# A change to a kernel

A Trainium2 kernel in raw Bass. Each change is traced through the code before it is run; then its result is given, and at the end why.

## The inputs

From the reference program:

~~~python
kernel_name = 'mk_flamingo_gated_d2_seqx_r4_fb84e5'
~~~

The reference program's inputs, by name, type and shape:

~~~text
x: float32 [16, 100, 512]
ctx_512: float32 [16, 361, 128]
g_xattn: float32 [2]
g_ffn: float32 [2]
L0_xattn_Wq: float32 [2048, 512]
L0_xattn_w_kc_q: float32 [16, 128, 384]
L0_xattn_w_kc_kv: float32 [16, 128, 128]
L0_xattn_W_qr: float32 [16, 384, 64]
L0_xattn_W_kr: float32 [16, 128, 64]
L0_xattn_Wo: float32 [512, 2048]
L0_ffn_w_gate: float32 [2048, 512]
L0_ffn_w_up: float32 [2048, 512]
L0_ffn_w_down: float32 [512, 2048]
L1_xattn_Wq: float32 [512, 512]
L1_xattn_Wkv_expand: float32 [1024, 128]
L1_xattn_Wout: float32 [512, 512]
L1_ffn_Wr: float32 [512, 7]
L1_ffn_br: float32 [7]
L1_ffn_gate_bias: float32 [7]
L1_ffn_Wup: float32 [7, 512, 512]
L1_ffn_bup: float32 [7, 512]
L1_ffn_Wgate: float32 [7, 512, 512]
L1_ffn_bgate: float32 [7, 512]
L1_ffn_Wdown: float32 [7, 512, 512]
L1_ffn_bdown: float32 [7, 512]
L1_ffn_Wsu: float32 [512, 512]
L1_ffn_bsu: float32 [512]
L1_ffn_Wsg: float32 [512, 512]
L1_ffn_bsg: float32 [512]
L1_ffn_Wsd: float32 [512, 512]
L1_ffn_bsd: float32 [512]
~~~

## The kernel

This version passes the check below. Parts that the changes do not touch are left out, as marked.

~~~python
from contextlib import ExitStack
import concourse.bass as bass
from concourse import mybir
from concourse.alu_op_type import AluOpType as ALU
F32 = mybir.dt.float32
F32R = mybir.dt.float32r
BF16 = mybir.dt.bfloat16
I32 = mybir.dt.int32
ACT = mybir.ActivationFunctionType
AX = mybir.AxisListType
B, S, D = 16, 100, 512
L, DC = 361, 128
LE = L + L % 2
KC = D // 128
EPS = 1e-5
H0, DK, CQ, R = 16, 128, 384, 64
PAIRS = H0 // 2
CB = CQ // 128
# ... lines 19 to 21 left out
NT = 400
# ... lines 23 to 32 left out
        self.ident = self.sbuf("identity", [128, 128])
# ... lines 34 to 41 left out
        self.ps = ctx.enter_context(nc.psum_tensor("banks", [128, 8, 512], F32))
    def sbuf(self, name, shape, dt=F32, ctx=None):
        return (ctx or self.ctx).enter_context(self.nc.sbuf_tensor(name, shape, dt))
    def sem(self, name):
        s = self.nc.alloc_semaphore(name)
        self.stage_sems.append(s)
        return s
# ... lines 49 to 86 left out
    nc, ps = core.nc, core.ps
# ... lines 88 to 91 left out
        def sb(name, shape, dt=F32):
            return core.sbuf(tag + name, shape, dt, own)
        def sem(name):
            return core.sem(tag + name)
# ... lines 96 to 106 left out
        rank = sb("q_rank", [2 * R, NT])
# ... lines 108 to 123 left out
        turn, kept, kv_roped = sem("turn"), sem("kept"), sem("kv_roped")
# ... lines 125 to 241 left out
        b_psum, b_done = sem("qbig_psum"), sem("qbig_roped")
# ... lines 243 to 358 left out
                def turn_probs(n, j):
                    pe.wait_ge(s_norm, n * ITEMS + j + 1)
                    if j >= 1:
                        pe.wait_ge(t_out, n * ITEMS + j)
                    for c in range(LCN):
                        mm = pe.transpose(ps[0:LC, T_BANK, c * S:(c + 1) * S],
                                          prob[:, j % 4, c * LC:(c + 1) * LC], core.ident[0:S, 0:S])
                    mm.then_inc(t_psum, 1)
# ... lines 367 to 441 left out
                def high(n, u):
                    act.wait_ge(a_psum, n * UNITS + u + 1)
                    if u >= 2:
                        act.wait_ge(b_psum, (n * UNITS + u - 1) * CB)
                    act.copy(qh[:, u % 2, :], ps[:, u % 2, 0:NT]).then_inc(a_high, 1)
# ... lines 447 to 507 left out
                def low(n, u):
                    dve.wait_ge(a_high, n * UNITS + u + 1)
                    dve.tensor_tensor(ql[:, u % 2, :], ps[:, u % 2, 0:NT], qh[:, u % 2, :].bitcast(F32),
                                      ALU.subtract).then_inc(a_low, 1)
# ... lines 512 to 593 left out
def quantised_ffn(core, w_ffn):
    nc, ps = core.nc, core.ps
    tag = "qf_"
    GATE, UP, DOWN = range(3)
    with ExitStack() as own:
        def sb(name, shape, dt=F32):
            return core.sbuf(tag + name, shape, dt, own)
        def sem(name):
            return core.sem(tag + name)
# ... lines 603 to 631 left out
        with nc.Block() as block:
# ... lines 633 to 654 left out
            def _(act):
# ... lines 656 to 667 left out
                def x_round(g):
                    act.wait_ge(n_small, 2 * g + 2)
                    for k in range(XG):
                        t = g * XG + k
                        act.activation(xn[g % 2][:, k, :], xn[g % 2][:, k, :], ACT.Identity,
                                       bias=rnd[0:S, 0:1], scale=xinv[:, t:t + 1]).then_inc(n_mul, 1)
# ... lines 674 to 776 left out
        with nc.Block() as block:
            @block.tensor
            def _(pe):
# ... lines 780 to 789 left out
                def turn(t, par, first=False):
                    pe.wait_ge(h_q, t + 1)
                    for half in range(2):
                        if not first:
                            pe.wait_ge(t_out, t * 2 + half - 1)
                        for k in range(IC // 2):
                            i = half * (IC // 2) + k
                            mm = pe.transpose(pst(half)[:, k, :], hq[:, par, i * 128:(i + 1) * 128],
                                              identb[0:S, 0:S])
                        mm.then_inc(t_psum, 1)
# ... lines 800 to 818 left out
            def _(act):
                def own_scale(t, par):
                    act.copy(gs[:, par:par + 1], gscale[:, bass.ds(t, 1)]).then_inc(gs_ready, 1)
                def widen(t, par, c):
                    act.wait_ge(gs_ready, t + 1)
                    act.wait_ge(g_psum, t * NC + c + 1)
                    act.activation(h[:, par, c * 512:(c + 1) * 512], ps[0:S, c % 2, :], ACT.Silu,
                                   scale=gs[:, par:par + 1]).then_inc(g_out, 1)
                def turn(t, par):
                    for half in range(2):
                        act.wait_ge(t_psum, t * 2 + half + 1)
                        act.copy(hqt[:, par, half * (IC // 2):(half + 1) * (IC // 2), :], pst(half)).then_inc(t_out, 1)
# ... lines 831 to 872 left out
                def add(t, par):
                    dve.wait_ge(o_psum, t + 1)
                    x = core.x[:, bass.ds(t, 1), :].rearrange("p t d -> p (t d)")
                    dve.scalar_tensor_tensor(out=x, in0=ps[0:S, 6 + par, :], scalar=oscale[:, par:par + 1],
                                             in1=x, op0=ALU.mult, op1=ALU.add).then_inc(o_add, 1)
# ... lines 878 to 890 left out
HD = D // H1
# ... lines 892 to 895 left out
def causal_attention(core, ctx_in, w_att):
    nc, ps = core.nc, core.ps
    tag = "ca_"
    with ExitStack() as own:
        def sb(name, shape, dt=F32):
            return core.sbuf(tag + name, shape, dt, own)
        def sem(name):
            return core.sem(tag + name)
# ... lines 904 to 960 left out
        with nc.Block() as block:
            @block.tensor
            def _(pe):
# ... lines 964 to 975 left out
                def turn(g, j):
                    pe.wait_ge(s_norm, g * ITEMS + j + 1)
                    if j >= 2:
                        pe.wait_ge(t_out, g * ITEMS + j - 1)
                    for h in range(HPB):
                        mm = pe.transpose(ps[0:S, 2 + j % 2, h * S:(h + 1) * S], p[:, j % 4, h, :],
                                          core.ident[0:S, 0:S])
                    mm.then_inc(t_psum, 1)
# ... lines 984 to 1056 left out
            def _(act):
# ... lines 1058 to 1067 left out
                def queries(g, c):
                    act.wait_ge(q_psum, g * KC + c + 1)
                    act.activation(qt[:, c].rearrange("p b s -> p (b s)"), ps[:, 4 + c % 2, 0:NT], ACT.Copy,
                                   scale=float(HD) ** -0.5).then_inc(q_out, 1)
                with act.Fori(0, B // GB) as g:
# ... lines 1073 to 1086 left out
                    for s in range(SLOTS):
# ... lines 1088 to 1095 left out
                        if s < ITEMS:
                            act.wait_ge(s_max, g * ITEMS + s + 1)
                            for h in range(HPB):
                                act.activation(p[:, s % 4, h, :], p[:, s % 4, h, :], ACT.Exp,
                                               bias=mx[:, s % 4, h:h + 1]).then_inc(s_exp, 1)
# ... lines 1101 to 1116 left out
            def _(dve):
                with dve.Fori(0, B // GB) as g:
                    for t in range(GB):
# ... lines 1120 to 1127 left out
                        if t >= 1:
                            dve.wait_ge(x_high, g * GB + t)
                            dve.tensor_tensor(xtl[:, :, (t - 1) * S:t * S],
                                              ps[:, 2 + (t - 1) % 2, 0:KC * S].rearrange("p (k s) -> p k s", k=KC),
                                              xth[:, :, (t - 1) * S:t * S].bitcast(F32), ALU.subtract).then_inc(x_low, 1)
                    dve.wait_ge(x_high, g * GB + GB)
                    dve.tensor_tensor(xtl[:, :, (GB - 1) * S:],
                                      ps[:, 2 + (GB - 1) % 2, 0:KC * S].rearrange("p (k s) -> p k s", k=KC),
                                      xth[:, :, (GB - 1) * S:].bitcast(F32), ALU.subtract).then_inc(x_low, 1)
                    for s in range(SLOTS):
# ... lines 1138 to 1157 left out
                        if s >= PV_AT and (s - PV_AT) % KC == 0:
                            b = (s - PV_AT) // KC
                            dve.wait_ge(m_high, g * GB + b + 1)
                            dve.scalar_tensor_tensor(out=ol[:, b % 2].rearrange("p c s -> p (c s)"),
                                                     in0=ps[:, 5, 0:KC * S], scalar=core.gates[:, 1:2],
                                                     in1=oh[:, b % 2].rearrange("p c s -> p (c s)").bitcast(F32),
                                                     op0=ALU.mult, op1=ALU.subtract).then_inc(m_low, 1)
# ... lines 1165 to 1169 left out
E = 7
EA = E + 1
MATS = 3
UP, GATE, DOWN = range(MATS)
BT = 128
BN = 2 * BT
N_TOK = B * S
ROWS = N_TOK + BT
SH_TILES = -(-N_TOK // BT)
SH = -(-SH_TILES // 2)
RB = E + (2 * N_TOK - E) // BN
# ... lines 1181 to 1186 stand in the diff
    return 2 * j if j < SH else SH_TILES + 2 * (j - SH)
def version_of(j):
    return max(0, j - SH + 1)
def first_block(v):
    return v + SH - 1 if v else 0
def expert_ffn(core, w_exp, b_exp, b_down, w_router, b_router, order, tokens, out):
    nc, ps = core.nc, core.ps
# ... lines 1194 to 1196 left out
    with ExitStack() as own:
        def sb(name, shape, dt=F32):
            return core.sbuf(tag + name, shape, dt, own)
        def sem(name):
            return core.sem(tag + name)
        raw = sb("raw_weights", [128, MATS, KC * D])
        wh, wl = sb("weights_high", [128, MATS, KC * D], F32R), sb("weights_low", [128, MATS, KC * D], F32R)
        xn = sb("xn", [S, 4, D])
        xth, xtl = sb("xn_t_high", [128, 2, KC, S], F32R), sb("xn_t_low", [128, 2, KC, S], F32R)
        xg = sb("block_rows", [128, 2, 2, D])
        xbh, xbl = sb("block_t_high", [128, 2, KC, BN], F32R), sb("block_t_low", [128, 2, KC, BN], F32R)
        uh, ul = sb("u_high", [128, KC, BN], F32R), sb("u_low", [128, KC, BN], F32R)
        gh, gl = sb("g_high", [128, KC, BN], F32R), sb("g_low", [128, KC, BN], F32R)
        sg, gm = sb("silu_gate", [128, 2, BN]), sb("g", [128, KC, BN])
# ... lines 1211 to 1219 stand in the diff
        seq = sb("order", [128, E + RB])
        logit, biased = sb("logits", [S, B, E]), sb("biased", [S, B, E])
        one, two, hit = sb("first", [S, B, E]), sb("second", [S, B, E]), sb("hit", [S, B, E])
        both, earlier = sb("chosen", [S, B, E]), sb("earlier_in_tile", [S, B, E])
        top = sb("top", [S, B])
        before, ones = sb("before", [S, S]), sb("ones", [S, 128])
# ... lines 1226 to 1232 left out
        entry = sb("entry", [S, B, 2, 2], I32)
        tab = sb("slots", [128, RT, 2], I32)
        ns = NormSems(core, tag)
# ... lines 1236 to 1241 stand in the diff
        rows_pad, out_pad, tab_pad = sem("rows_pad"), sem("out_pad"), sem("table_pad")
        step_done, d_exp, r_exp = sem("router_step"), sem("less_max"), sem("router_exp")
        chosen, ranked, moved = sem("chosen"), sem("ranked"), sem("rank_moved")
        pg_done, pg_t, pg_out, b_psum, b_add = sem("probs"), sem("probs_turned"), sem("probs_t_out"), sem("bias_psum"), sem("bias_added")
        out_init, entries, filed, tab_in = sem("out_init"), sem("entries"), sem("table_filed"), sem("table_in")
# ... lines 1247 to 1249 left out
        t_psum, xb_high, xb_low = sem("block_turned"), sem("block_high"), sem("block_low")
        u_psum, u_high, u_low = sem("u_psum"), sem("u_high"), sem("u_low")
        g_psum, g_silu, g_mul, g_high, g_low = sem("g_psum"), sem("g_silu"), sem("g_mul"), sem("g_high"), sem("g_low")
        d_psum = sem("down_psum")
        y_act, y_dve = sem("y_first"), sem("y_second")
# ... lines 1255 to 1262 stand in the diff
            return ps[:, 2:4, :].rearrange("p b (k n) -> p (b k) n", k=2)[:, :, 0:n]
        def mat(w, m):
            return w[:, m, :].rearrange("p (k d) -> p k d", k=KC)
        def bias_of(j, m, c):
            v = version_of(j)
            return bsel[:, v, m * KC + c:m * KC + c + 1]
        def scale_of(tile):
            if tile < SH_TILES:
                return core.gates[:, 3:4]
            return tab[:, tile - SH_TILES, 1:2].bitcast(F32)
        def rows_in(j):
            if j < SH:
                return xg_in[j % 2], 16 * (j // 2 + 1)
            return xr_in[j % 2], 32 * len(range(SH + (SH + j) % 2, j + 1, 2))
        def slot_uses(tile):
            return 16 * (tile // YS + 1)
        def y_wait(eng, tile):
            if tile >= YS:
                eng.wait_ge(y_added[tile % YS], slot_uses(tile - YS))
        def second_tiles(j):
# ... lines 1283 to 1289 stand in the diff
                def load(e, m):
                    sp.dma_start(raw[:, m, :], w_exp[e, m]).then_inc(w_in[m], 16)
                def rows_of(j):
                    n = tiles_of(j)
                    last = min(B - 1, (BN * j + BT * n - 1) // S)
                    for k in range(4):
                        sp.wait_ge(rows_out[k], 16 * len(range(k, last + 1, 4)))
                    if BN * j + BT * n > N_TOK:
                        sp.wait_ge(rows_pad, 16)
                    if j >= 2:
                        sp.wait_ge(t_psum, j - 1)
# ... lines 1301 to 1311 stand in the diff
                sp.dma_start(rows[N_TOK:ROWS, :], zero[:]).then_inc(rows_pad, 16)
                sp.dma_start(out[N_TOK:ROWS, :], zero[:]).then_inc(out_pad, 16)
                sp.dma_start(table.rearrange("(p j) c -> p (j c)", p=BT), tab[:].rearrange("p j c -> p (j c)")).then_inc(tab_pad, 16)
                for t in range(B):
                    sp.wait_ge(normed, t + 1)
                    sp.dma_start(rows[t * S:(t + 1) * S, :], xn[:, t % 4, :]).then_inc(rows_out[t % 4], 16)
                    if t == 5:
                        rows_of(0)
# ... lines 1320 to 1323 left out
                for g in range(4):
                    sp.wait_ge(b_add, 4 * g + 4)
                    sp.dma_start(out[4 * g * S:(4 * g + 4) * S, :].rearrange("(t s) d -> s t d", t=4),
                                 core.x[:, 4 * g:4 * g + 4, :]).then_inc(out_init, 16)
                rows_of(4)
                sp.wait_ge(owners, 2)
                for v in range(1, RB + 1):
                    e = sp.value_load(owner_i[0:1, v - 1:v], min_val=0, max_val=E - 1)
                    for m in range(MATS):
                        sp.wait_ge(w_low[m], v)
# ... lines 1334 to 1342 stand in the diff
                    j = first_block(v)
                    act.wait_ge(w_in[m], (v + 1) * 16)
                    if v and m == UP:
                        act.wait_ge(u_psum, j * KC)
                    elif v and m == GATE:
                        act.wait_ge(g_psum, j * KC)
                    elif v:
                        act.wait_ge(d_psum, first_tile(j))
                    act.copy(wh[:, m, :], raw[:, m, :]).then_inc(w_high[m], 1)
                def row_norm(t):
# ... lines 1353 to 1355 left out
                    act.activation(xn[:, t % 4, :], core.x[:, t, :], ACT.Identity, bias=core.nmr[:, t:t + 1],
                                   scale=core.rstd[:, t:t + 1]).then_inc(normed, 1)
                def block_high(j):
                    act.wait_ge(t_psum, j + 1)
                    act.copy(xbh[:, j % 2, :, 0:width(j)], turnb(width(j))).then_inc(xb_high, 1)
                def up_high(j):
                    n = width(j)
# ... lines 1363 to 1371 stand in the diff
                            if j * KC + c >= 2:
                                act.wait_ge(g_mul, j * KC + c - 1)
                            act.activation(sg[:, c % 2, 0:n], gateb(c, n), ACT.Silu, bias=bias_of(j, GATE, c)).then_inc(g_silu, 1)
# ... lines 1375 to 1385 stand in the diff
                row_norm(1)
                for t in range(B):
# ... lines 1388 to 1391 left out
                        act.wait_ge(x_free, t - 1)
                    act.copy(xth[:, t % 2], ps[:, t % 2, 0:KC * S].rearrange("p (k s) -> p k s", k=KC)).then_inc(x_high, 1)
# ... lines 1394 to 1423 stand in the diff
                def step(ins):
                    done[0] += 1
                    ins.then_inc(step_done, 1)
                    dve.wait_ge(step_done, done[0])
                def low(v, m):
                    dve.wait_ge(w_high[m], v + 1)
                    dve.tensor_tensor(wl[:, m, :], raw[:, m, :], wh[:, m, :].bitcast(F32),
                                      ALU.subtract).then_inc(w_low[m], 1)
                def block_low(j):
                    n = width(j)
                    dve.wait_ge(xb_high, j + 1)
                    dve.tensor_tensor(xbl[:, j % 2, :, 0:n], turnb(n), xbh[:, j % 2, :, 0:n].bitcast(F32),
                                      ALU.subtract).then_inc(xb_low, 1)
                def up_low(j):
# ... lines 1438 to 1459 stand in the diff
                    dve.wait_ge(x_free, B)
                    seqs = seq[0:S, 0:E].unsqueeze(1).to_broadcast(wide)
                    step(dve.tensor_tensor(logit[:], ps[0:S, 4, 0:B * EA].rearrange("p (t e) -> p t e", t=B)[:, :, 0:E],
# ... lines 1463 to 1477 left out
                    dve.tensor_tensor(hit[:], logit[:], tops, ALU.subtract).then_inc(d_exp, 1)
                def weigh():
                    dve.wait_ge(r_exp, 1)
                    step(dve.tensor_reduce(top[:], hit[:], AX.X, ALU.add))
                    step(dve.reciprocal(top[:], top[:]))
                    step(dve.tensor_scalar(top[:], top[:], core.gates[0:S, 3:4], None, ALU.mult))
# ... lines 1484 to 1489 stand in the diff
                def place():
                    dve.wait_ge(moved, 2)
# ... lines 1492 to 1494 left out
                    step(dve.tensor_scalar(blocks[:], upto[:, :, B - 1], BN / 2 - 0.75, 1.0 / BN, ALU.add, ALU.mult))
# ... lines 1496 to 1513 left out
                    for k, which in enumerate((one, two)):
                        step(dve.tensor_tensor(hit[:], which[:], pg[:, :, 0:E], ALU.mult))
                        dve.tensor_reduce(entry[:, :, k, 1].bitcast(F32), hit[:], AX.X, ALU.add).then_inc(entries, 1)
# ... lines 1517 to 1528 left out
                def choose_biases():
                    blocks_e = [128, RB, E]
                    for k in range(2 * KC):
                        step(dve.tensor_tensor(past[:], mine[:], bias[:, 0:E, k].unsqueeze(1).to_broadcast(blocks_e), ALU.mult))
                        ins = dve.tensor_reduce(bsel[:, 1:RB + 1, k], past[:], AX.X, ALU.add)
                        if k == 2 * KC - 1:
                            ins.then_inc(bias_ready, 1)
# ... lines 1536 to 1542 stand in the diff
                dve.tensor_tensor(wrl[:], wr[:], wrh[:].bitcast(F32), ALU.subtract).then_inc(r_split, 1)
                dve.tensor_copy(bsel[:, 0, :], bias[:, E, :]).then_inc(bias_ready, 1)
                for t in range(B):
                    dve.wait_ge(x_high, t + 1)
                    dve.tensor_tensor(xtl[:, t % 2], ps[:, t % 2, 0:KC * S].rearrange("p (k s) -> p k s", k=KC),
# ... lines 1548 to 1579 stand in the diff
                    if j == 3:
# ... lines 1581 to 1594 stand in the diff
                pool.affine_select(out=before[:], in_=before[:], compare_op=ALU.is_gt, fill=0.0, base=0,
                                   pattern=[[1, S]], channel_multiplier=-1).then_inc(consts, 1)
# ... lines 1597 to 1599 left out
                def gather(j):
                    pool.wait_ge(t_psum, j - 1)
                    for i in range(2):
                        at = first_tile(j) + i - SH_TILES
                        pool.indirect_dma_start(out=xg[:, j % 2, i, :], out_offset=None, in_=rows,
                                                in_offset=bass.IndirectOffsetOnAxis(ap=tab[:, at, 0:1], axis=0)
                                                ).then_inc(xr_in[j % 2], 16)
                def add(tile):
                    if tile < SH_TILES:
                        pool.wait_ge(*((y_dve, tile // 2 + 1) if tile % 2 else (y_act, tile // 2 + 1)))
                        pool.dma_start(out[tile * BT:(tile + 1) * BT, :], y[:, tile % YS, :],
                                       accum_op=ALU.add).then_inc(y_added[tile % YS], 16)
                        return
                    j = SH + (tile - SH_TILES) // 2
                    if (tile - SH_TILES) % 2:
                        pool.wait_ge(y_dve, second_tiles(j))
                    else:
                        pool.wait_ge(y_act, j + 1)
                    pool.wait_ge(y_added[(tile - 1) % YS], slot_uses(tile - 1))
                    pool.indirect_dma_start(out=out, out_offset=bass.IndirectOffsetOnAxis(ap=tab[:, tile - SH_TILES, 0:1], axis=0),
                                            in_=y[:, tile % YS, :], in_offset=None,
                                            compute_op=ALU.add).then_inc(y_added[tile % YS], 16)
                def file(k):
                    t, c = k // 2, k % 2
                    pool.indirect_dma_start(out=table, out_offset=bass.IndirectOffsetOnAxis(ap=row[:, t, c:c + 1], axis=0),
# ... lines 1625 to 1634 stand in the diff
                    if j == ADD_FROM:
# ... lines 1636 to 1648 stand in the diff
                                           gh[:, c, 0:width(j)].bitcast(F32), ALU.subtract).then_inc(g_low, 1)
                        if j in FILE_AT:
# ... lines 1651 to 1656 stand in the diff
                    pool.wait_ge(y_added[k % YS], slot_uses(k))
            @block.tensor
            def _(pe):
                passes = ((0, 0), (0, 1), (1, 0))
                def turn(j):
                    pe.wait_ge(*rows_in(j))
                    if j:
# ... lines 1664 to 1669 stand in the diff
                                              xg[:, j % 2, i, k * 128:(k + 1) * 128], core.ident[:])
                    mm.then_inc(t_psum, 1)
                def up(j):
                    n, v = width(j), version_of(j)
                    pe.wait_ge(xb_low, j + 1)
                    pe.wait_ge(w_low[UP], v + 1)
# ... lines 1676 to 1697 stand in the diff
                            for i, (a, x) in enumerate(passes):
                                mm = pe.matmul(gateb(c, n), mat((wh, wl)[a], GATE)[:, k, c * 128:(c + 1) * 128],
# ... lines 1700 to 1720 stand in the diff
                        for i, (a, m) in enumerate(((xth, wrh), (xth, wrl), (xtl, wrh))):
                            mm = pe.matmul(ps[0:S, 4, t * EA:(t + 1) * EA], a[:, t % 2, k, :], m[:, k, :],
                                           start=(k == 0 and i == 0), stop=(k == KC - 1 and i == 2))
                    mm.then_inc(x_free, 1)
                def rank():
                    pe.wait_ge(consts, 5)
                    pe.wait_ge(chosen, 1)
                    flat = both[:].rearrange("p b e -> p (b e)")
                    pe.matmul(ps[0:S, 6, 0:B * E], before[:], flat, start=True, stop=True)
                    pe.matmul(ps[:, 6, B * E:2 * B * E], ones[:], flat, start=True, stop=True).then_inc(ranked, 1)
                pe.wait_ge(r_split, 2)
                for t in range(B + 1):
                    if t < B:
# ... lines 1734 to 1736 left out
                        for k in range(KC):
                            mm = pe.transpose(ps[:, t % 2, k * S:(k + 1) * S], xn[:, t % 4, k * 128:(k + 1) * 128],
                                              core.ident[0:S, 0:S])
                        mm.then_inc(x_t, 1)
# ... lines 1741 to 1775 stand in the diff
    with ExitStack() as ctx:
        core = Core(nc, ctx)
        for half in range(2):
            latent_attention(core, half, x, ctx_512, g_xattn, g_ffn, w_pack, rope_q, rope_k, half == 0)
# ... lines 1780 to 1790 left out
def layouts(np, inputs):
# ... lines 1792 to 1795 left out
    wr = a["L0_xattn_W_qr"]
    wr = np.stack([wr, np.roll(wr, -(CQ // 2), axis=1)], 0)
    wr = wr.reshape(2, PAIRS, 2, CB, 128, R).transpose(1, 4, 0, 3, 2, 5).reshape(PAIRS, 128, -1)
# ... lines 1799 to 1812 left out
    gate, up, down = (a["L0_ffn_w_" + k].T for k in ("gate", "up", "down"))
# ... lines 1814 to 1823 left out
    bias = np.stack([np.concatenate([a["L1_ffn_" + n], a["L1_ffn_" + m][None]], 0)
# ... lines 1825 to 1827 left out
    wr = np.zeros((D, EA), np.float32)
# ... lines 1829 to 1846 left out
~~~

## The check

Each version is built for the chip and then run in the instruction-level simulator with its race detector on. The run must end, and the outputs must be finite and agree with the reference within bounds. A version can fail by a data race, a semaphore race, a deadlock, NaN or inf, wrong values, a read of memory that it has not written, or a refusal by the build. The simulator fills memory that was never written with NaN and refuses most reads of bytes that still belong to an earlier tile.

## Change 1, to the kernel above

~~~diff
--- before.py
+++ after.py
@@ -1181,6 +1181,7 @@
 RT = 2 * RB
 BLOCKS = SH + RB
 YS = 8
+PGW = 64 + EA
 def tiles_of(j):
     return SH_TILES - 2 * (SH - 1) if j == SH - 1 else 2
 def first_tile(j):
@@ -1211,9 +1212,10 @@
         y = sb("block_out", [128, YS, D])
         zero = sb("zero_rows", [128, D])
         bias, bsel = sb("biases", [128, EA, 2 * KC]), sb("block_biases", [128, RB + 1, 2 * KC])
-        bd = sb("bias_down", [EA, D])
+        bd, bdr = sb("bias_down", [PGW, D]), sb("bias_down_parts", [PGW, D], F32R)
         pg = sb("gated_probs", [S, B, EA])
-        pgt = sb("gated_probs_t", [EA, B, S])
+        pgr = sb("gated_probs_parts", [S, B, PGW], F32R)
+        pgt = sb("gated_probs_t", [PGW, B, S], F32R)
         wr = sb("router", [128, KC, EA])
         wrh, wrl = sb("router_high", [128, KC, EA], F32R), sb("router_low", [128, KC, EA], F32R)
         br = sb("router_bias", [S, 2, E])
@@ -1236,6 +1238,7 @@
         w_in = [sem(f"weights_in{m}") for m in range(MATS)]
         w_high, w_low = [sem(f"weights_high{m}") for m in range(MATS)], [sem(f"weights_low{m}") for m in range(MATS)]
         small_in, consts, tri_one = sem("small_in"), sem("consts"), sem("before_one")
+        bias_zero, bias_split, pg_zero, pg_split = sem("bias_zero"), sem("bias_split"), sem("probs_zero"), sem("probs_split")
         r_split = sem("router_split")
         normed, x_t, x_high, x_low, x_free = sem("normed"), sem("x_transposed"), sem("x_high"), sem("x_low"), sem("x_routed")
         rows_out = [sem(f"rows_out{k}") for k in range(4)]
@@ -1255,8 +1258,8 @@
         y_added = [sem(f"y_added{k}") for k in range(YS)]
         def width(j):
             return BT * tiles_of(j)
-        def upb(c, n):
-            return ps[:, c % 2, c // 2 * BN:c // 2 * BN + n]
+        def upb(j, c, n):
+            return ps[:, 6 * (j % 2) + c % 2, c // 2 * BN:c // 2 * BN + n]
         def gateb(c, n):
             return ps[:, 4 + c % 2, c // 2 * BN:c // 2 * BN + n]
         def turnb(n):
@@ -1283,7 +1286,7 @@
             return sum(tiles_of(i) - 1 for i in range(j + 1))
         BIAS_AT = (1, 2)
         FILE_AT = (1, 2, 3, 4)
-        ADD_FROM = 3
+        ADD_FROM = 4
         with nc.Block() as block:
             @block.sync
             def _(sp):
@@ -1301,11 +1304,14 @@
                     sp.dma_start(xg[:, j % 2, 0:n, :],
                                  rows[BN * j:BN * j + BT * n, :].rearrange("(i p) d -> p i d", i=n)
                                  ).then_inc(xg_in[j % 2], 16)
-                for dst, src in ((wr[:], w_router), (bias[:], b_exp), (bd[:], b_down),
+                for dst, src in ((wr[:], w_router), (bias[:], b_exp),
                                  (br[:].rearrange("p a e -> p (a e)"), b_router.rearrange("(o a) e -> o (a e)", o=1).to_broadcast([S, 2 * E])),
                                  (seq[:], order.rearrange("(o e) -> o e", o=1).to_broadcast([128, E + RB])),
                                  (entry[:], tokens)):
                     sp.dma_start(dst, src).then_inc(small_in, 16)
+                sp.wait_ge(bias_zero, 1)
+                for k in range(3):
+                    sp.dma_start(bd[32 * k:32 * k + EA, :], b_down).then_inc(small_in, 16)
                 for m in range(MATS):
                     load(E, m)
                 sp.wait_ge(consts, 2)
@@ -1334,9 +1340,9 @@
                         sp.dma_start(raw[:, m, :], w_exp[bass.ds(e, 1), m].rearrange("e p d -> p (e d)")).then_inc(w_in[m], 16)
                     if v == 1:
                         rows_of(5)
+                        rows_of(6)
                         sp.wait_ge(filed, 16 * 2 * B)
                         sp.dma_start(tab[:].rearrange("p j c -> p (j c)"), table.rearrange("(p j) c -> p (j c)", p=BT)).then_inc(tab_in, 16)
-                        rows_of(6)
             @block.scalar
             def _(act):
                 def high(v, m):
@@ -1363,9 +1369,9 @@
                     act.wait_ge(bias_ready, 1 if j < SH else 2)
                     for c in range(KC):
                         act.wait_ge(u_psum, j * KC + c + 1)
-                        act.activation(uh[:, c, 0:n], upb(c, n), ACT.Identity, bias=bias_of(j, UP, c)).then_inc(u_high, 1)
+                        act.activation(uh[:, c, 0:n], upb(j, c, n), ACT.Identity, bias=bias_of(j, UP, c)).then_inc(u_high, 1)
                 def gate(j):
-                    n = width(j)
+                    n, v = width(j), version_of(j)
                     for c in range(KC + 1):
                         if c < KC:
                             act.wait_ge(g_psum, j * KC + c + 1)
@@ -1375,11 +1381,18 @@
                         if c >= 1:
                             act.wait_ge(g_mul, j * KC + c)
                             act.copy(gh[:, c - 1, 0:n], gm[:, c - 1, 0:n]).then_inc(g_high, 1)
+                        if c == 1 and v and first_block(v) == j:
+                            high(v, DOWN)
+                def turn_probs(half):
+                    for k in range(2):
+                        act.wait_ge(pg_t, 2 * half + k + 1)
+                        act.copy(pgt[:, 8 * half + 4 * k:8 * half + 4 * k + 4, :].rearrange("p t s -> p (t s)"),
+                                 ps[0:PGW, 2 + k, 0:4 * S]).then_inc(pg_out, 1)
                 def first_out(j):
                     tile = first_tile(j)
                     act.wait_ge(d_psum, tile + 1)
                     y_wait(act, tile)
-                    act.activation(y[:, tile % YS, :], ps[:, 6, :], ACT.Copy, scale=scale_of(tile)).then_inc(y_act, 1)
+                    act.activation(y[:, tile % YS, :], ps[:, 4, :], ACT.Copy, scale=scale_of(tile)).then_inc(y_act, 1)
                 norm_stats_act(act, core, ns, range(B))
                 act.wait_ge(ns.rstd, 6)
                 row_norm(0)
@@ -1394,30 +1407,27 @@
                     if t in (4, 7, 10):
                         high(0, (t - 4) // 3)
                 block_high(0)
+                up_high(0)
+                act.wait_ge(d_exp, 1)
+                act.activation(hit[:], hit[:], ACT.Exp).then_inc(r_exp, 1)
+                block_high(1)
                 for j in range(BLOCKS):
-                    v = version_of(j)
-                    up_high(j)
-                    if v and first_block(v) == j:
-                        high(v, DOWN)
+                    gate(j)
                     if j == 0:
-                        act.wait_ge(d_exp, 1)
-                        act.activation(hit[:], hit[:], ACT.Exp).then_inc(r_exp, 1)
-                    if j == BIAS_AT[0]:
-                        for k in range(4):
-                            act.wait_ge(pg_t, k + 1)
-                            act.copy(pgt[:, 4 * k:4 * k + 4, :].rearrange("p t s -> p (t s)"),
-                                     ps[0:EA, 2 + k, 0:4 * S]).then_inc(pg_out, 1)
-                    nxt = j + 1 < BLOCKS and version_of(j + 1) != v
+                        turn_probs(0)
                     if j + 1 < BLOCKS:
-                        block_high(j + 1)
-                    if nxt:
-                        high(v + 1, UP)
-                    gate(j)
-                    if nxt:
-                        high(v + 1, GATE)
-                    if j >= SH and j == SH:
+                        if version_of(j + 1) != version_of(j):
+                            high(version_of(j + 1), GATE)
+                        up_high(j + 1)
+                    if j == 0:
+                        turn_probs(1)
+                    if j + 2 < BLOCKS and version_of(j + 2) != version_of(j + 1):
+                        high(version_of(j + 2), UP)
+                    if j == SH:
                         act.wait_ge(tab_in, 16)
                     first_out(j)
+                    if j + 2 < BLOCKS:
+                        block_high(j + 2)
             @block.vector
             def _(dve):
                 done = [0]
@@ -1438,22 +1448,32 @@
                     n = width(j)
                     for c in range(KC):
                         dve.wait_ge(u_high, j * KC + c + 1)
-                        dve.scalar_tensor_tensor(out=ul[:, c, 0:n], in0=upb(c, n), scalar=bias_of(j, UP, c),
+                        dve.scalar_tensor_tensor(out=ul[:, c, 0:n], in0=upb(j, c, n), scalar=bias_of(j, UP, c),
                                                  in1=uh[:, c, 0:n].bitcast(F32), op0=ALU.add,
                                                  op1=ALU.subtract).then_inc(u_low, 1)
+                        if j - 1 in BIAS_AT:
+                            add_bias(8 * BIAS_AT.index(j - 1) + KC + c)
                 def gate(j):
-                    n = width(j)
+                    n, v = width(j), version_of(j)
                     for c in range(KC):
                         dve.wait_ge(g_silu, j * KC + c + 1)
                         if j:
                             dve.wait_ge(g_low, (j - 1) * KC + c + 1)
-                        dve.scalar_tensor_tensor(out=gm[:, c, 0:n], in0=upb(c, n), scalar=bias_of(j, UP, c),
+                        dve.scalar_tensor_tensor(out=gm[:, c, 0:n], in0=upb(j, c, n), scalar=bias_of(j, UP, c),
                                                  in1=sg[:, c % 2, 0:n], op0=ALU.add, op1=ALU.mult).then_inc(g_mul, 1)
+                        if c == 1 and v and first_block(v) == j:
+                            low(v, DOWN)
+                        if j in BIAS_AT:
+                            add_bias(8 * BIAS_AT.index(j) + c)
+                def add_bias(t):
+                    dve.wait_ge(b_psum, t + 1)
+                    dve.tensor_tensor(core.x[:, t, :], core.x[:, t, :], ps[0:S, 2 + t % 2, :],
+                                      ALU.add).then_inc(b_add, 1)
                 def second_out(j):
                     tile = first_tile(j) + 1
                     dve.wait_ge(d_psum, tile + 1)
                     y_wait(dve, tile)
-                    dve.tensor_scalar(y[:, tile % YS, :], ps[:, 7, :], scale_of(tile), None, ALU.mult).then_inc(y_dve, 1)
+                    dve.tensor_scalar(y[:, tile % YS, :], ps[:, 5, :], scale_of(tile), None, ALU.mult).then_inc(y_dve, 1)
                 wide = [S, B, E]
                 tops = top[:].unsqueeze(2).to_broadcast(wide)
                 def choose():
@@ -1484,6 +1504,13 @@
                     dve.tensor_scalar(pg[:, :, E:EA], pg[:, :, E:EA], core.gates[0:S, 3:4], None,
                                       ALU.mult).then_inc(pg_done, 1)
                     dve.tensor_tensor(pg[:, :, 0:E], hit[:], tops, ALU.mult).then_inc(pg_done, 1)
+                    dve.wait_ge(pg_done, 2)
+                    dve.wait_ge(pg_zero, 1)
+                    dve.tensor_copy(pgr[:, :, 0:EA], pg[:]).then_inc(pg_split, 1)
+                    dve.wait_ge(pg_split, 1)
+                    dve.tensor_copy(pgr[:, :, 32:32 + EA], pgr[:, :, 0:EA].bitcast(F32)).then_inc(pg_split, 1)
+                    dve.tensor_tensor(pgr[:, :, 64:PGW], pg[:], pgr[:, :, 0:EA].bitcast(F32),
+                                      ALU.subtract).then_inc(pg_split, 1)
                     dve.wait_ge(ranked, 1)
                     dve.tensor_copy(earlier[:].rearrange("p b e -> p (b e)"), ps[0:S, 6, 0:B * E]).then_inc(moved, 1)
                     dve.tensor_copy(count[:], ps[:, 6, B * E:2 * B * E].rearrange("p (b e) -> p e b", b=B)).then_inc(moved, 1)
@@ -1536,7 +1563,7 @@
                         else:
                             step(ins)
                 norm_stats_dve(dve, core, ns, range(B))
-                dve.wait_ge(small_in, 96)
+                dve.wait_ge(small_in, 128)
                 step(dve.tensor_copy(bsel[:, 0, :], bias[:, E, :]))
                 dve.tensor_copy(wrh[:], wr[:]).then_inc(r_split, 1)
                 dve.wait_ge(r_split, 1)
@@ -1548,32 +1575,28 @@
                                       xth[:, t % 2].bitcast(F32), ALU.subtract).then_inc(x_low, 1)
                     if t in (5, 8, 11):
                         low(0, (t - 5) // 3)
+                dve.tensor_copy(bdr[:], bd[:]).then_inc(bias_split, 1)
+                dve.wait_ge(bias_split, 1)
+                dve.tensor_tensor(bdr[32:32 + EA, :], bd[32:32 + EA, :], bdr[32:32 + EA, :].bitcast(F32),
+                                  ALU.subtract).then_inc(bias_split, 1)
                 block_low(0)
                 choose()
                 dve.wait_ge(consts, 6)
+                up_low(0)
+                weigh()
+                block_low(1)
                 for j in range(BLOCKS):
-                    v = version_of(j)
-                    nxt = j + 1 < BLOCKS and version_of(j + 1) != v
                     if j == SH:
+                        dve.wait_ge(tab_in, 16)
+                    gate(j)
+                    if j + 1 == SH:
                         dve.wait_ge(bias_ready, 2)
-                        dve.wait_ge(tab_in, 16)
-                    up_low(j)
-                    if v and first_block(v) == j:
-                        low(v, DOWN)
-                    if j == 0:
-                        weigh()
-                    if j in BIAS_AT:
-                        for t in range(8 * BIAS_AT.index(j), 8 * BIAS_AT.index(j) + 8):
-                            dve.wait_ge(b_psum, t + 1)
-                            dve.tensor_tensor(core.x[:, t, :], core.x[:, t, :], ps[0:S, 6 + t % 2, :],
-                                              ALU.add).then_inc(b_add, 1)
                     if j + 1 < BLOCKS:
-                        block_low(j + 1)
-                    if nxt:
-                        low(v + 1, UP)
-                    gate(j)
-                    if nxt:
-                        low(v + 1, GATE)
+                        if version_of(j + 1) != version_of(j):
+                            low(version_of(j + 1), GATE)
+                        up_low(j + 1)
+                    if j + 2 < BLOCKS and version_of(j + 2) != version_of(j + 1):
+                        low(version_of(j + 2), UP)
                     if j == 0:
                         place()
                         own()
@@ -1581,14 +1604,18 @@
                         choose_biases()
                     if tiles_of(j) == 2:
                         second_out(j)
+                    if j + 2 < BLOCKS:
+                        block_low(j + 2)
             @block.gpsimd
             def _(pool):
+                pool.memset(bd[:], 0.0).then_inc(bias_zero, 1)
                 pool.memset(zero[:], 0.0).then_inc(consts, 1)
                 pool.iota(tab[:].rearrange("p j c -> p (j c)"), pattern=[[0, 2 * RT]], base=N_TOK,
                           channel_multiplier=1).then_inc(tri_one, 1)
                 pool.wait_ge(tri_one, 1)
                 pool.memset(tab[:, :, 1:2].bitcast(F32), 0.0).then_inc(consts, 1)
                 pool.memset(pg[:], 1.0).then_inc(consts, 1)
+                pool.memset(pgr[:].bitcast(F32), 0.0).then_inc(pg_zero, 1)
                 pool.memset(ones[:], 1.0).then_inc(consts, 1)
                 pool.memset(before[:], 1.0).then_inc(tri_one, 1)
                 pool.wait_ge(tri_one, 2)
@@ -1625,10 +1652,6 @@
                                             in_=entry[:, t, c, :], in_offset=None).then_inc(filed, 16)
                 added = 0
                 for j in range(BLOCKS):
-                    if SH <= j + 2 < BLOCKS:
-                        if j + 2 == SH:
-                            pool.wait_ge(tab_in, 16)
-                        gather(j + 2)
                     if j == FILE_AT[0]:
                         pool.wait_ge(entries, 3)
                         pool.wait_ge(tab_pad, 16)
@@ -1636,13 +1659,16 @@
                         pool.wait_ge(out_init, 64)
                         pool.wait_ge(out_pad, 16)
                     ready = first_tile(j)
-                    adds = list(range(added, min(added + (4 if j < SH else 2), ready))) if j >= ADD_FROM else []
+                    adds = list(range(added, min(added + (4 if j < SH + 1 else 2), ready))) if j >= ADD_FROM else []
                     added += len(adds)
                     if j == SH + 1:
                         for k in range(SH_TILES - YS, SH_TILES):
                             pool.wait_ge(y_added[k % YS], slot_uses(k))
                     for c in range(KC):
-                        if c < len(adds):
+                        if j > SH + 1:
+                            if c % 2 == 0 and c // 2 < len(adds):
+                                add(adds[c // 2])
+                        elif c < len(adds):
                             add(adds[c])
                         pool.wait_ge(g_high, j * KC + c + 1)
                         pool.tensor_tensor(gl[:, c, 0:width(j)], gm[:, c, 0:width(j)],
@@ -1651,6 +1677,10 @@
                             n = 2 * B // len(FILE_AT) // KC
                             for k in range(n):
                                 file((FILE_AT.index(j) * KC + c) * n + k)
+                    if SH <= j + 3 < BLOCKS:
+                        if j + 3 == SH:
+                            pool.wait_ge(tab_in, 16)
+                        gather(j + 3)
                 for tile in range(added, TILES):
                     add(tile)
                 for k in range(TILES - YS, TILES):
@@ -1664,6 +1694,8 @@
                         pe.wait_ge(xb_low, j)
                     if j == 2:
                         pe.wait_ge(pg_out, 4)
+                    if j - 2 in BIAS_AT:
+                        pe.wait_ge(b_add, 8 * BIAS_AT.index(j - 2) + 8)
                     for i in range(tiles_of(j)):
                         for k in range(KC):
                             mm = pe.transpose(ps[:, 2 + k // 2, k % 2 * BN + i * BT:k % 2 * BN + (i + 1) * BT],
@@ -1676,22 +1708,26 @@
                     for c in range(KC):
                         if c >= 2:
                             pe.wait_ge(u_low, j * KC + c - 1)
-                        elif j:
-                            pe.wait_ge(g_mul, (j - 1) * KC + c + 3)
+                        elif j >= 2:
+                            pe.wait_ge(g_mul, (j - 2) * KC + c + 3)
                         for k in range(KC):
                             for i, (a, x) in enumerate(passes):
-                                mm = pe.matmul(upb(c, n), mat((wh, wl)[a], UP)[:, k, c * 128:(c + 1) * 128],
+                                mm = pe.matmul(upb(j, c, n), mat((wh, wl)[a], UP)[:, k, c * 128:(c + 1) * 128],
                                                (xbh, xbl)[x][:, j % 2, k, 0:n],
                                                start=(k == 0 and i == 0), stop=(k == KC - 1 and i == 2))
                         mm.then_inc(u_psum, 1)
+                        if j - 1 in BIAS_AT:
+                            down_bias(8 * BIAS_AT.index(j - 1) + KC + c)
                 def gate(j):
                     n, v = width(j), version_of(j)
                     pe.wait_ge(w_low[GATE], v + 1)
                     for c in range(KC):
                         if c >= 2:
                             pe.wait_ge(g_silu, j * KC + c - 1)
+                        elif j and c < tiles_of(j - 1):
+                            pe.wait_ge(*((y_dve, second_tiles(j - 1)) if c else (y_act, j)))
                         elif j:
-                            pe.wait_ge(g_silu, (j - 1) * KC + c + 3)
+                            pe.wait_ge(g_silu, j * KC)
                         for k in range(KC):
                             if c == 0:
                                 pe.wait_ge(u_low, j * KC + k + 1)
@@ -1700,21 +1736,40 @@
                                                (uh, ul)[x][:, k, 0:n],
                                                start=(k == 0 and i == 0), stop=(k == KC - 1 and i == 2))
                         mm.then_inc(g_psum, 1)
+                        if j in BIAS_AT:
+                            down_bias(8 * BIAS_AT.index(j) + c)
                 def down(j):
                     v = version_of(j)
                     pe.wait_ge(w_low[DOWN], v + 1)
-                    if j:
-                        pe.wait_ge(y_act, j)
-                        pe.wait_ge(y_dve, second_tiles(j - 1))
-                    for k in range(KC):
-                        pe.wait_ge(g_low, j * KC + k + 1)
-                        for t in range(tiles_of(j)):
+                    pe.wait_ge(g_silu, (j + 1) * KC)
+                    for t in range(tiles_of(j)):
+                        for k in range(KC):
+                            if t == 0:
+                                pe.wait_ge(g_low, j * KC + k + 1)
                             for i, (a, x) in enumerate(passes):
-                                mm = pe.matmul(ps[:, 6 + t, :], (gh, gl)[x][:, k, t * BT:(t + 1) * BT],
+                                mm = pe.matmul(ps[:, 4 + t, :], (gh, gl)[x][:, k, t * BT:(t + 1) * BT],
                                                mat((wh, wl)[a], DOWN)[:, k, :],
                                                start=(k == 0 and i == 0), stop=(k == KC - 1 and i == 2))
-                            if k == KC - 1:
-                                mm.then_inc(d_psum, 1)
+                        mm.then_inc(d_psum, 1)
+                def turn_probs(half):
+                    if half == 0:
+                        pe.wait_ge(pg_split, 3)
+                        pe.wait_ge(xb_low, 2)
+                    else:
+                        pe.wait_ge(pg_out, 2)
+                    for t in range(8 * half, 8 * half + 8):
+                        mm = pe.transpose(ps[0:PGW, 2 + t // 4 % 2, t % 4 * S:(t % 4 + 1) * S],
+                                          pgr[:, t, :].bitcast(F32), core.ident[0:S, 0:S])
+                        if t % 4 == 3:
+                            mm.then_inc(pg_t, 1)
+                def down_bias(t):
+                    pe.wait_ge(pg_out, t // 4 + 1)
+                    if t % 8 == 0:
+                        pe.wait_ge(bias_split, 2)
+                        pe.wait_ge(xb_low, BIAS_AT[t // 8] + 2)
+                    if t % 8 >= 2:
+                        pe.wait_ge(b_add, t - 1)
+                    pe.matmul(ps[0:S, 2 + t % 2, :], pgt[:, t, :], bdr[:], start=True, stop=True).then_inc(b_psum, 1)
                 def route(t):
                     pe.wait_ge(x_low, t + 1)
                     for k in range(KC):
@@ -1741,35 +1796,21 @@
                     if t >= 1:
                         route(t - 1)
                 turn(0)
+                up(0)
+                rank()
+                turn(1)
                 for j in range(BLOCKS):
-                    up(j)
+                    gate(j)
                     if j == 0:
-                        rank()
-                        turn(1)
+                        turn_probs(0)
                         pe.wait_ge(moved, 2)
-                    if j == BIAS_AT[0]:
-                        pe.wait_ge(pg_done, 2)
-                        pe.wait_ge(xb_low, 2)
-                        pe.wait_ge(g_silu, KC)
-                        for t in range(B):
-                            mm = pe.transpose(ps[0:EA, 2 + t // 4, t % 4 * S:(t % 4 + 1) * S], pg[:, t, :],
-                                              core.ident[0:S, 0:S])
-                            if t % 4 == 3:
-                                mm.then_inc(pg_t, 1)
-                    if j in BIAS_AT:
-                        pe.wait_ge(y_act, j)
-                        pe.wait_ge(y_dve, second_tiles(j - 1))
-                        for t in range(8 * BIAS_AT.index(j), 8 * BIAS_AT.index(j) + 8):
-                            pe.wait_ge(pg_out, t // 4 + 1)
-                            if t >= 2:
-                                pe.wait_ge(b_add, t - 1)
-                            pe.matmul(ps[0:S, 6 + t % 2, :], pgt[:, t, :], bd[:], start=True, stop=True).then_inc(b_psum, 1)
-                    if 1 <= j and j + 1 < BLOCKS:
-                        turn(j + 1)
-                    gate(j)
-                    if j in BIAS_AT:
-                        pe.wait_ge(b_add, 8 * BIAS_AT.index(j) + 8)
+                    if j + 1 < BLOCKS:
+                        up(j + 1)
+                    if j == 0:
+                        turn_probs(1)
                     down(j)
+                    if j + 2 < BLOCKS:
+                        turn(j + 2)
 TILES = SH_TILES + RT
 def build(nc, x, ctx_512, g_xattn, g_ffn, w_pack, rope_q, rope_k, w_ffn, w_att,
           w_exp, b_exp, b_down, w_router, b_router, order, tokens, out):
~~~

### Trace

1. The hunks, in order.
 - PGW = 64 + 8 = 72.
 - `bd`, new `bdr`, new `pgr` and `pgt` are 72 wide; four semaphores are new.
 - `upb` alternates banks 0,1 (even j) and 6,7 (odd j). ADD_FROM goes from 3 to 4.
 - SP: three `b_down` loads after `bias_zero`; `rows_of(6)` moves before the table load.
 - ACT, DVE and PE: software-pipelined loops. Outputs move to banks 4,5 and bias matmuls to banks 2,3. `down` runs tile by tile.
 - Pool: two memsets, new add pacing, and `gather(j + 3)` at the end of an iteration.
 - Constants: SH_TILES = 13, SH = 7, RB = 7 + 3193//256 = 19, BLOCKS = 26. Block 6 has one tile.

2. Does `small_in` reach 128? Left in the list are `wr`, `bias`, `br`, `seq` and `entry`, five DMAs. Three `bd` loads make eight, and 8*16 = 128. `sp.wait_ge(bias_zero, 1)` orders them behind the Pool memset of all 72 rows. DVE reads `bd` after 128, so every row is written.

3. Bias arithmetic. `bdr` is round(bd) in rows 0..7, 32..39 and 64..71. After `bias_split` 1, rows 32..39 become bd minus the rounded part. `pgr` holds high, high and low at columns 0, 32 and 64. The product is hi*hi + hi*lo + lo*hi. The gaps are zero through `pg_zero`, which DVE awaits. The second and third DVE writes wait on `pg_split` 1, covering their read of columns 0:8. Partition starts 0 and 32 agree within each instruction. The transpose reads `pgr` as F32 with an F32 identity, and ACT writes `pgt` as F32R. For the matmul, `pgt[:, t, :]` is [72,100] and `bdr` is [72,512], giving 512 fp32 columns, one bank. Values hold.

4. Startup. PE: turn(0), up(0), rank, turn(1), gate(0). DVE: choose, up_low(0), weigh, block_low(1), gate(0). ACT: up_high(0), exp, block_high(1), gate(0). up(0) at c=2 needs `u_low` 1, behind choose only. rank needs `chosen`, made in choose. weigh needs `r_exp`, which follows up_high(0), and `ranked`, which follows up(0). No cycle appears. Router logits in bank 4 are read in choose, inside `step`, before `u_low` 1 releases gate(0).

5. Banks 2,3. turn_probs(0) waits `xb_low` 2, so turn(1) is evacuated. turn_probs(1) waits `pg_out` 2 and turn(2) waits `pg_out` 4. down_bias(0) waits `xb_low` 3, the evacuation of turn(2). Each t%8 >= 2 waits `b_add` t-1, the previous user of its bank. turn(3) waits `b_add` 8; down_bias(8) waits `xb_low` 4; turn(4) waits `b_add` 16. No unordered use remains.

6. Can gate(1) and add_bias deadlock? PE issues c=0, bias 0, c=1, bias 1, then c=2 (`g_silu` 5), then bias 2 (`b_add` 1). DVE reaches add_bias(0) after g_mul of c=0, which needs only silu 0. Bias 3 needs add 1 and bias 4, in up(2), needs add 2. Bias 6 needs add 4, which DVE does after up_low(2) c=0, from u_psum c=0. It flows.

7. Banks 0,1 and 6,7. up(j) at c=0 waits `g_mul` (j-2)*4+3, after reads of c=0 and c=2; c=1 waits +4. c>=2 waits `u_low` of the same bank's earlier half. up(1) has no such wait, but rank's bank 6 is drained before `pe.wait_ge(moved, 2)`. DVE gate(j) reads the other bank pair from ACT up_high(j+1). Clean.

8. Banks 4,5. down(j) waits all of `g_silu` for block j. gate(j+1) at c=0 waits `y_act` j+1 and at c=1 waits `y_dve`. At j=7, tiles_of(6)=1 sends c=1 to `g_silu` 28, correct because down(6) never touched bank 5. PE writes bank 5 for tile 1 while ACT may read bank 4; those are distinct banks.

9. With `down` finishing tile 0 first, can ACT overwrite `gh` while tile 1 reads it? first_out waits only for tile 0. ACT's next `gh` write follows silu c=0 of the next block, which waits that block's `g_psum`, and the gate matmul follows down on PE. The Trainium skill, in TensorE: Matmul & The Clock Gate, states that matmuls complete in program order. Closed. `uh` and `ul` are protected alike: up(j+1)'s `u_psum` follows gate(j). `xbh` of block j+2 follows turn(j+2), behind up(j).

10. Weights. high(1,UP) at j=5 waits `u_psum` 28, after up(6). high(1,GATE) at j=6 waits `g_psum` 28. high(1,DOWN), in gate(7) after c=1, waits `d_psum` 13 = first_tile(7). DVE's low calls come in the same order. SP's v=2 DOWN load waits `w_low[DOWN]` 2, made in gate(7). high(3,UP), which needs the later v=3 UP load, runs after gate(7). Hence no cycle. The last is first_block(19) = 25.

11. SP and table. The three later `rows_of` calls need `t_psum` 3, 4 and 5, from turn(2), turn(3) and turn(4). SP awaits `b_add` 16 before rows_of(4); add 15 is in up_low(3), before PE reaches turn(4). Filing ends in Pool iteration 4, then `tab_in`, then gather(7), which also waits `t_psum` 6 from turn(5) at PE iteration 3. turn(7) is at PE iteration 5. gather(j+3) waits turn(j+1), the previous user of its `xg` slot; `xr_in` counts 32 per use.

12. Output slots. Tile 8 needs tile 0 added; Pool iteration 4 adds 0..3 before the matching `g_high` waits. Iterations 5 and 6 add 4..7 and 8..11, iteration 7 adds 12, iteration 8 adds 13 and 14. Tile 17 at block 9 needs tile 9, already added. The wait at j=8 covers tiles 5..12 before the first routed add.

13. Space, in bytes per partition. Weights 73728, xn 8192, xth/xtl 6400, xg 8192, block parts 16384, u and g parts 16384, sg/gm 6144, y 16384, zero 2048: 153856. Biases 896, bd/bdr 4096, pg 512, pgr 4608, pgt 6400: 170368. Router 384, br 56, seq 104, seven [S,B,E] 3136, top/before/ones 864, entry 256, tab 304: 175472. core.x is 32768 and the identity 512: 208752. The Trainium skill, in SBUF — State Buffer, gives about 208 KiB usable. That leaves about 4,100 for lines 1226 to 1232 and the rest of Core. The names used elsewhere (`count`, `upto`, `mine`, `past`, `row` and small ones) suggest about 2500 to 3500, plus a few hundred for statistics. Those declarations are left out, so a refusal is possible but not shown.

14. Do other waits still use the old 96? None is printed, and the DVE one is raised. `bias_ready` 2 comes from choose_biases under `if j == 3:`, before up_high(7) in iteration 6. DVE and ACT wait `tab_in` before their block 7 outputs.

15. Forecast: a pass. The riskiest access is the rewrite of `gh` beside tile 1 of `down`, closed by the next block's `g_psum` wait. The residual risk is the SBUF total, within a few hundred bytes to 2 KiB of the limit.

Verdict before the run: it passes the check (chance of passing: 72 in 100).

### Result

The version passed the check.

## Why change 1 passed

A near version failed with a data race:

~~~text
PsumBankConflict: PSUM bank conflict (core 0): Activation READ(banks) and the earlier DVE READ(banks) both use PSUM bank 6, partitions 0-31, and nothing orders them: the earlier instruction is DVE instruction #2432 and engine Activation is only synchronized with DVE instructions through #2431.
[cut]
~~~

From that version to this one:

~~~diff
--- before.py
+++ after.py
@@ -1341,7 +1341,7 @@
                     if v == 1:
                         rows_of(5)
+                        rows_of(6)
                         sp.wait_ge(filed, 16 * 2 * B)
                         sp.dma_start(tab[:].rearrange("p j c -> p (j c)"), table.rearrange("(p j) c -> p (j c)", p=BT)).then_inc(tab_in, 16)
-                        rows_of(6)
             @block.scalar
             def _(act):
@@ -1393,5 +1393,5 @@
                     act.wait_ge(d_psum, tile + 1)
                     y_wait(act, tile)
-                    act.activation(y[:, tile % YS, :], ps[:, 6, :], ACT.Copy, scale=scale_of(tile)).then_inc(y_act, 1)
+                    act.activation(y[:, tile % YS, :], ps[:, 4, :], ACT.Copy, scale=scale_of(tile)).then_inc(y_act, 1)
                 norm_stats_act(act, core, ns, range(B))
                 act.wait_ge(ns.rstd, 6)
@@ -1474,5 +1474,5 @@
                     dve.wait_ge(d_psum, tile + 1)
                     y_wait(dve, tile)
-                    dve.tensor_scalar(y[:, tile % YS, :], ps[:, 7, :], scale_of(tile), None, ALU.mult).then_inc(y_dve, 1)
+                    dve.tensor_scalar(y[:, tile % YS, :], ps[:, 5, :], scale_of(tile), None, ALU.mult).then_inc(y_dve, 1)
                 wide = [S, B, E]
                 tops = top[:].unsqueeze(2).to_broadcast(wide)
@@ -1653,8 +1653,4 @@
                 added = 0
                 for j in range(BLOCKS):
-                    if SH <= j + 3 < BLOCKS:
-                        if j + 3 == SH:
-                            pool.wait_ge(tab_in, 16)
-                        gather(j + 3)
                     if j == FILE_AT[0]:
                         pool.wait_ge(entries, 3)
@@ -1682,4 +1678,8 @@
                             for k in range(n):
                                 file((FILE_AT.index(j) * KC + c) * n + k)
+                    if SH <= j + 3 < BLOCKS:
+                        if j + 3 == SH:
+                            pool.wait_ge(tab_in, 16)
+                        gather(j + 3)
                 for tile in range(added, TILES):
                     add(tile)
~~~

The easiest place to break is the PSUM bank that `first_out` and `second_out` read. `upb` now puts odd blocks in banks 6 and 7, and block j+1's up projection is issued before `down(j)`. ACT's `first_out(0)` therefore runs near DVE's `up_low(1)`.

It waits only for `d_psum`. PE reached `down(0)` after `up(1)`, whose last DVE wait, at c=3, is `u_low` 6. That covers block 1's c=0 and c=1, not the bank 6 read at c=2.

The near version kept `ps[:, 6, :]` in `first_out` while `down` wrote `ps[:, 4 + t, :]`, and its message names an unordered ACT read and DVE read of bank 6. The DVE side is likely `up_low(1)` at c=2. Reading 6 and 7 there would also have taken the wrong data (not run).

In the passing version `ps[:, 4, :]` and `ps[:, 5, :]` keep both readers off the up banks. The moves of `rows_of(6)` and `gather(j + 3)` touch no PSUM bank. By the code, the `gather` move removes a separate fault: Pool would have waited for `tab_in` at the start of iteration 4, before that iteration's filings, which `tab_in` needs (not run). Banks 4 and 5 are shared in order: `down` waits `pe.wait_ge(g_silu, (j + 1) * KC)`, and the next gate matmuls wait `y_act` and `y_dve`.

The deciding rule is that two engines may not touch one bank and quadrant unordered, reads included. The message applies it, and the Trainium skill, in PSUM — Partial Sum Buffer, measured the collision on trn2.

The trace in hindsight. The forecast was right. Steps 7 and 8 decided it: the up banks alternate, and `down` and the gates share banks 4 and 5 behind `y_act`, `y_dve` and `g_silu`. Neither asked whether ACT's output read could meet a DVE read in the up banks, which is the near version's fault.

Step 4 is false in "behind choose only": `dve.wait_ge(consts, 6)` also stands between `choose()` and `up_low(0)`. It closes no cycle, since Pool's constants need nothing from PE.

Step 6 is false in "which needs only silu 0": in `gate(1)` the `g_mul` of c=0 also waits for `g_low` 1, from Pool's work on block 0. That wait closes no cycle either, since Pool's iteration 0 waits only for `g_high` of block 0.

Step 13 is false in its 864 bytes for top, before and ones: they take 64 + 400 + 512 = 976. The named sum is therefore 208864 and leaves about 4,000 bytes, and the estimate for the rest rests on left-out declarations. The build settles that doubt.

To carry over. When pipelining puts the next block's matmuls before this block's output and moves results to other banks, match each output reader's bank to its writer. Then check that bank against reads by the other engine, because two reads also collide.
